# A change to a kernel

A Trainium2 kernel in raw Bass. Each change is traced through the code before it is run; then its result is given, and at the end why.

## The inputs

The reference program's inputs, by name, type and shape:

~~~text
L0_attn_x: float32 [16, 256, 128]
L0_attn_W_qkv: float32 [384, 128]
L0_attn_W_out: float32 [128, 128]
L0_ffn_centroids: float32 [16, 128]
L0_ffn_expert_biases: float32 [16]
L0_ffn_Wr: float32 [16, 128, 128]
L0_ffn_br: float32 [16, 128]
L0_ffn_Ws: float32 [2, 128, 128]
L0_ffn_bs: float32 [2, 128]
L1_attn_ln_gamma: float32 [128]
L1_attn_ln_beta: float32 [128]
L1_attn_w_qkv: float32 [128, 3072]
L1_attn_w_out: float32 [1024, 128]
L1_ffn_w1_w: float32 [512, 128]
L1_ffn_w1_s: float32 [512]
L1_ffn_w2_w: float32 [512, 128]
L1_ffn_w2_s: float32 [512]
L1_ffn_h1_w: float32 [512, 512]
L1_ffn_h1_s: float32 [512]
L1_ffn_h2_w: float32 [512, 512]
L1_ffn_h2_s: float32 [512]
L1_ffn_w3_w: float32 [128, 512]
L1_ffn_w3_s: float32 [128]
~~~

## The kernel

This version passes the check below. Parts that the changes do not touch are left out, as marked.

~~~python
import concourse.bass as bass
from concourse import mybir
from contextlib import ExitStack
def block_kernel(nc, x, w, const, out):
    F32 = mybir.dt.float32
    F32R = mybir.dt.float32r
    U32 = mybir.dt.uint32
    ALU = mybir.AluOpType
    ACT = mybir.ActivationFunctionType
    AX = mybir.AxisListType
    P = 128
    SEQS, LEN, E = x.shape
# ... lines 13 to 32 left out
    with ctx:
# ... lines 34 to 154 left out
        n_xnT = [None, *(sem(f"n_xnT{r}") for r in range(1, 5))]
        v_chain = [None, *(sem(f"v_chain{r}") for r in range(1, 5))]
        p_chain = [None, *(sem(f"p_chain{r}") for r in range(1, 5))]
        def reached(count):
            return max(count, 0) if isinstance(count, int) else count
        def at_most_all(count):
            return min(count, SEQS) if isinstance(count, int) else count
# ... lines 162 to 166 left out
        def i_is(i, *ns):
            return isinstance(i, int) and i in ns
# ... lines 169 to 245 left out
                    if final:
                        ins.then_inc(n_xn[r], 1)
                return piece
            pieces = [*with_aggregate(post_stats), post_apply]
            for k in range(PRE[r]):
                pieces += [*with_aggregate(pre_stats(k)), pre_apply(k)]
            return pieces
        def norm_marks(r):
            return T * ROUNDS[r] + (T if PRE[r] == 2 else 0)
        def rstd_pool(pool, r, i, k):
            wait_apart(pool, n_stats[r], i * ROUNDS[r] + k + 1, s_nhalf, 1)
            nc.gpsimd.tensor_scalar(ve[:, :], mv[:, :, 1], EPS, None, ALU.add).then_inc(p_chain[r], 1)
            pool.wait_ge(p_chain[r], i * ROUNDS[r] + k + 1)
            nc.gpsimd.tensor_tensor(rstd[:, :], ve[:, :], nhalf[:, 0:T], ALU.pow).then_inc(n_rstd[r], 1)
        def residual_pool(pool, r, i):
            pool.wait_ge(n_yn[r], i + 1)
            xs = seq_tiles(X, i)
            nc.gpsimd.tensor_tensor(xs, xs, yn[:, :, :], ALU.add).then_inc(n_x[r], 1)
        def norm_pool(pool, r, i, k):
            rstd_pool(pool, r, i, k)
            if k == 0 and POST[r]:
                residual_pool(pool, r, i)
        def norm_tensor(pe, r, i, NT=NT):
            pe.wait_ge(n_xn[r], i + 1)
            pe.wait_ge(n_xnT[r], reached(i))
            for t in range(T):
                ins = nc.tensor.transpose(NT[:, t * P:(t + 1) * P], xn[:, t, :], ident[:, :])
            ins.then_inc(n_tp[r], 1)
        def norm_scalar(act, r, i, NT=NT):
            act.wait_ge(n_tp[r], i + 1)
            if r == 2:
                ins = nc.scalar.activation(seq_cols(XnT, i), NT, ACT.Identity, bias=gb[:, 1:2], scale=gb[:, 0:1])
            else:
                ins = nc.scalar.activation(seq_cols(XnT, i), NT, ACT.Copy)
            ins.then_inc(n_xnT[r], 1)
        def pool_xT(pool, l, i, p):
            last_use, per_seq = ((a_v, 1), (b_sh, 1))[l]
            pool.wait_ge(last_use, reached(per_seq * (i - 1)))
            if l == MOE and i_is(i, 0, 1):
                pool.wait_ge(a_v, SEQS)
                pool.wait_ge(n_xnT[1], i + 1)
            nc.gpsimd.tensor_copy(xT[:, p, :], seq_cols(XnT, i)).then_inc(x_ready[l], 1)
        carve = carver(la_work, LA_WORK)
        VA, HW = LA_D + 1, 32
        neg = carve(BLK)
        ex = carve(BLK)
        qk = carve(2, BLK)
        qblk = carve(2, LA_PER_GROUP, LEN)
        va = carve(2, T, LA_HEADS * HW)
        at_all = carve(T * LA_GROUPS * LA_PER_GROUP * P)
        at = at_all.rearrange("p (t g j l) -> p t g j l", t=T, g=LA_GROUPS, j=LA_PER_GROUP)
        ktok = carve(P)
        state = carve(LA_HEADS, HW)
        den = carve(LA_HEADS)
        rden = carve(LA_HEADS)
        o = carve(T, E)
        oT = carve(LEN)
        nt = carve(BLK)
        QKB, TB, NB = bank[1], bank[2], bank[3]
        KTB = TB[:, 256:256 + P]
        STB = TB[:, 256:256 + LA_HEADS * VA].rearrange("p (h c) -> p h c", c=VA)
        SC = bank[4:8]
        NH = NB[:, :].rearrange("p (h c) -> p h c", c=HW)
        a_neg, a_exp, a_feat, a_qb, a_va = (
            sem(n) for n in ("a_neg", "a_exp", "a_feat", "a_qb", "a_va"))
        a_s, a_m, a_me, a_ma = (sem(n) for n in ("a_s", "a_m", "a_me", "a_ma"))
        a_kt, a_ktok, a_sg, a_state = (sem(n) for n in ("a_kt", "a_ktok", "a_sg", "a_state"))
        a_nd, a_nt, a_tn, a_den, a_rden, a_o, a_ot, a_oT = (
            sem(n) for n in ("a_nd", "a_nt", "a_tn", "a_den", "a_rden", "a_o", "a_ot", "a_oT"))
        G4 = LA_GROUPS
        GROUP_ROWS = LA_PER_GROUP * LA_D
        def tiles_done(i, t):
            return T * i + t + 1
        def la_qk_tensor(pe, i, p):
            pe.wait_ge(x_ready[LA], i + 1)
            pe.wait_ge(a_feat, reached(i))
            nc.tensor.matmul(QKB[:, 0:LEN], la_qkv[:, 0:E], xT[:, p, :], start=True, stop=True)
            nc.tensor.matmul(QKB[:, LEN:2 * LEN], la_qkv[:, E:2 * E], xT[:, p, :], start=True, stop=True)\
                .then_inc(a_qk, 1)
        def la_v_tensor(pe, i, p):
# ... lines 326 to 332 stand in the diff
            ins.then_inc(a_v, 1)
        def la_feat_vector(dve, i, p, part):
            if part == 0:
                dve.wait_ge(a_qk, i + 1)
                dve.wait_ge(a_exp, reached(i))
                nc.vector.tensor_scalar(neg, QKB[:, :], 0.0, None, ALU.min).then_inc(a_neg, 1)
            else:
                dve.wait_ge(a_exp, i + 1)
                dve.wait_ge(a_nd, reached(T * (i - 1)))
                nc.vector.scalar_tensor_tensor(qk[:, p, :], QKB[:, :], 0.0, ex, ALU.max, ALU.add)\
                    .then_inc(a_feat, 1)
        def la_exp_scalar(act, i):
            act.wait_ge(a_neg, i + 1)
            act.wait_ge(a_feat, reached(i))
            nc.scalar.activation(ex, neg, ACT.Exp).then_inc(a_exp, 1)
        def la_v_scalar(act, i, p):
            act.wait_ge(a_v, i + 1)
            act.wait_ge(a_nd, reached(T * (i - 1)))
            nc.scalar.activation(va[:, p, :, :].rearrange("p t (h c) -> p (t h) c", c=HW)[:, :, 0:LA_D],
                                 TB[:, 0:T * E].rearrange("p (a c) -> p a c", c=LA_D), ACT.Copy)\
                .then_inc(a_va, 1)
        def la_blocks_scalar(act, i, p):
            act.wait_ge(a_feat, i + 1)
            act.wait_ge(a_nd, reached(T * (i - 1)))
            for j in range(LA_PER_GROUP):
                ins = nc.scalar.activation(qblk[:, p, j, :], qk[:, p, 0:LEN], ACT.Copy, scale=hm[:, j:j + 1])
            ins.then_inc(a_qb, 1)
        def la_scores_tensor(pe, i, p, t):
            if t == 0:
                pe.wait_ge(a_qb, i + 1)
            pe.wait_ge(a_m, reached((G4 - 1) * (T * i + t)))
            pe.wait_ge(a_me, reached(T * i + t))
            for g in range(LA_GROUPS):
                rows = slice(g * GROUP_ROWS, (g + 1) * GROUP_ROWS)
                nc.tensor.matmul(SC[g][:, :], qk[rows, p, LEN + t * P:LEN + (t + 1) * P],
                                 qblk[rows, p, :, t * P:(t + 1) * P], start=True, stop=True).then_inc(a_s, 1)
        tri4 = tri[:, :].rearrange("p (o l) -> p o l", o=1).to_broadcast([P, LA_PER_GROUP, P])
        def la_mask_vector(dve, i, t, g):
            dve.wait_ge(a_s, G4 * (T * i + t) + g + 1)
            dve.wait_ge(a_nd, reached(tiles_done(i - 1, t)))
            nc.vector.tensor_tensor(at[:, t, g, :, :], SC[g][:, :].rearrange("p (j l) -> p j l", j=LA_PER_GROUP),
                                    tri4, ALU.mult).then_inc(a_m, 1)
        def la_mask_scalar(act, i, t):
            act.wait_ge(a_s, G4 * (T * i + t) + 1)
            act.wait_ge(a_nd, reached(tiles_done(i - 1, t)))
            nc.scalar.activation(at[:, t, 0, :, :], SC[0][:, :].rearrange("p (j l) -> p j l", j=LA_PER_GROUP), ACT.Copy)\
                .then_inc(a_me, 1)
        def la_mask_pool(pool, i, t):
            wait_apart(pool, a_me, tiles_done(i, t), s_nhalf, 1)
            nc.gpsimd.tensor_tensor(at[:, t, 0, :, :], at[:, t, 0, :, :], tri4, ALU.mult).then_inc(a_ma, 1)
        def la_ktok_tensor(pe, i, p):
            pe.wait_ge(a_va, at_most_all(i + 2))
            pe.wait_ge(a_oT, reached(i))
            pe.wait_ge(a_feat, i + 1)
            nc.tensor.transpose(KTB, qk[:, p, LEN:LEN + P], ident[:, :]).then_inc(a_kt, 1)
        def la_ktok_scalar(act, i):
            act.wait_ge(a_kt, i + 1)
            act.wait_ge(a_sg, reached(i))
            nc.scalar.activation(ktok, KTB, ACT.Copy).then_inc(a_ktok, 1)
        def la_state_tensor(pe, i, p):
            pe.wait_ge(a_ktok, i + 1)
            nc.tensor.matmul(STB, ktok, va[:, p, 0, :].rearrange("p (h c) -> p h c", c=HW)[:, :, 0:VA],
                             start=True, stop=True).then_inc(a_sg, 1)
        def la_state_vector(dve, i):
            dve.wait_ge(a_sg, i + 1)
            dve.wait_ge(a_nd, reached(T * i))
            nc.vector.tensor_tensor(state[:, :, 0:VA], STB, sm[:, :, :], ALU.mult).then_inc(a_state, 1)
        def la_sums_tensor(pe, i, p, t):
            pe.wait_ge(a_o, reached(T * i + t))
            pe.wait_ge(a_va, i + 1)
            if t == 1:
                pe.wait_ge(a_state, i + 1)
                for g in range(LA_GROUPS):
                    nc.tensor.matmul(NB[:, g * P:(g + 1) * P],
                                     state[:, G4 * g:G4 * (g + 1), :].rearrange("p h c -> p (h c)"),
                                     qk[:, p, P:2 * P], start=(g == 0), stop=False)
            pe.wait_ge(a_m, (G4 - 1) * tiles_done(i, t))
            pe.wait_ge(a_ma, tiles_done(i, t))
            for g in range(LA_GROUPS):
                for j in range(LA_PER_GROUP):
# ... lines 413 to 436 left out
        def la_turn_tensor(pe, i):
            pe.wait_ge(a_o, T * (i + 1))
            pe.wait_ge(a_va, at_most_all(i + 3))
# ... lines 440 to 446 left out
        def la_out_tensor(pe, i):
            pe.wait_ge(a_oT, i + 1)
            pe.wait_ge(n_yn[1], reached(i))
            for t in range(T):
                ins = nc.tensor.matmul(Yt[:, t, :], oT[:, t * P:(t + 1) * P], la_out[:, :], start=True, stop=True)
            ins.then_inc(y_ready[LA], 1)
# ... lines 453 to 501 left out
        LA_LAG, LA_TURN_LAG = 2, 3
# ... lines 503 to 691 left out
        def sa_input_pool(pool, i, p):
            pool.wait_ge(n_xnT[2], i + 1)
# ... lines 694 to 791 left out
        def sa_turn_tensor(pe, i, a, j):
            n = i * QUADS + a
            pe.wait_ge(c_pn if j == 0 else c_pna, n + 1 if j == 0 else (QUAD - 1) * n + j)
            more = not i_is(i, SEQS - 1)
            if j == 0:
                if more:
# ... lines 798 to 800 left out
            elif j == 1:
                if more:
# ... lines 803 to 807 left out
            else:
                if more:
# ... lines 810 to 924 left out
        def ffn_input_vector(dve, i):
            dve.wait_ge(n_xnT[3], i + 1)
# ... lines 927 to 984 left out
        def ffn_out_tensor(pe, i):
            pe.wait_ge(d_a2, 2 * (i + 1))
            pe.wait_ge(y_ready[FFN], reached(i))
            if i_is(i, 0):
                pe.wait_ge(n_xnT[3], SEQS)
# ... lines 990 to 1038 left out
        def _(pool):
# ... lines 1040 to 1078 left out
            for i in range(SEQS - LA_LAG, SEQS):
                for k in range(ROUNDS[1]):
                    norm_pool(pool, 1, i, k)
            for i in range(SEQS - LA_LAG, SEQS):
                ffn_excess_pool(pool, i, i % 2)
            pool.wait_ge(n_xnT[1], SEQS)
            moe_far_pool(pool, 0, FAR)
            def moe_step(i, p):
                lag = not i_is(i, 0)
                if lag:
                    rstd_pool(pool, 2, i - 1, 0)
                if not i_is(i, SEQS - 2, SEQS - 1):
                    pool_xT(pool, MOE, i + 2, p)
                if lag:
                    residual_pool(pool, 2, i - 1)
                    rstd_pool(pool, 2, i - 1, 1)
                moe_far_pool(pool, i, 4 + FAR)
                if lag:
                    rstd_pool(pool, 2, i - 1, 2)
                if not i_is(i, SEQS - 1):
                    moe_far_pool(pool, i + 1, FAR)
            over_sequences(pool, moe_step)
            sa_input_pool(pool, 0, 0)
            sa_input_pool(pool, 1, 1)
            for a, kind in FIRST_UNITS:
                if kind == "v":
                    continue
                sa_rope_pool(pool, 0, 0, a, kind)
                if (a, kind) in SA_FIRST_ROUNDS:
                    norm_pool(pool, 2, SEQS - 1, SA_FIRST_ROUNDS.index((a, kind)))
            def sa_step(i, p):
                more = not (i_is(i, SEQS - 1))
                for a in range(QUADS):
                    two = behind(i, 2)
                    if a == 0 and two is not None:
                        rstd_pool(pool, 3, two, 0)
                    if a == 1 and two is not None:
                        residual_pool(pool, 3, two)
                    if a == 2 and two is not None:
                        rstd_pool(pool, 3, two, 1)
                    if a == SA_INPUT_SLOT and not i_is(i, SEQS - 2, SEQS - 1):
                        sa_input_pool(pool, i + 2, p)
                    sa_norm_pool(pool, i, a, 0)
                    if more:
                        sa_rope_pool(pool, i + 1, 1 - p, a, "q")
                    if more:
                        sa_rope_pool(pool, i + 1, 1 - p, a, "k")
            over_sequences(pool, sa_step, 4)
            for i in (SEQS - 2, SEQS - 1):
                for k in range(ROUNDS[3]):
                    norm_pool(pool, 3, i, k)
            def ffn_step(i, p):
                if not (i_is(i, 0)):
                    norm_pool(pool, 4, i - 1, 0)
            over_sequences(pool, ffn_step)
            norm_pool(pool, 4, SEQS - 1, 0)
        @block.vector
        def _(dve):
            chains = [Chain(dve, v_chain[r], n) for r, n in enumerate(
                (norm_marks(0), norm_marks(1), norm_marks(2), norm_marks(3), norm_marks(4)))]
            def run_piece(r, pieces, k, i, p):
                ch = chains[r]
                if k == 0:
                    ch.begin(i)
                ch.i = i
                pieces[k](i, p)
                if k == len(pieces) - 1:
                    ch.end()
            nc.vector.memset(va.rearrange("p a t c -> p (a t c)"), 0.0).then_inc(s_va, 1)
            nc.vector.memset(state.rearrange("p h c -> p (h c)"), 0.0).then_inc(s_va, 1)
            dve.wait_ge(s_va, 2)
            nc.vector.memset(va.rearrange("p a t (h c) -> p (a t h) c", c=HW)[:, :, LA_D:VA], 1.0).then_inc(s_va, 1)
            first_stats_vector(dve, 0)
            for c in range(CHUNKS):
                if c < CHUNKS - 1:
                    first_stats_vector(dve, c + 1)
                first_apply_vector(dve, c)
            dve.wait_ge(s_const, 16 * 7)
            for part in range(2):
                la_feat_vector(dve, 0, 0, part)
# ... lines 1159 to 1164 stand in the diff
                if not i_is(i, 0, 1, 2):
                    run_piece(1, n1, 3, i - LA_TURN_LAG, 1 - p)
# ... lines 1167 to 1182 stand in the diff
                if not i_is(i, 0, 1):
                    run_piece(1, n1, 2, i - LA_LAG, p)
            over_sequences(dve, la_step, 4)
            rch = Chain(dve, b_rch, MOE_ROUTER_MARKS)
            rch.begin(0)
            dve.wait_ge(s_gp, 2)
            for part in range(MOE_EXP_PART):
                moe_router_vector(dve, rch, 0, 0, part)
            dve.wait_ge(s_w[MOE], 16 * 4)
            nc.vector.tensor_tensor(Wsh[:, :], WsT[:, 0, :], WsT[:, 1, :], ALU.add).then_inc(s_wsh, 1)
            dve.wait_ge(s_wsh, 1)
            dve.wait_ge(s_ident, 16)
            nc.vector.scalar_tensor_tensor(Wsh[:, :], Wsh[:, :], 0.5, ident[:, :], ALU.mult, ALU.add).then_inc(s_wsh, 1)
            la_step(SEQS, 0)
            run_piece(1, n1, 3, SEQS - 2, 0)
            for part in range(MOE_EXP_PART, MOE_ROUTER_PARTS):
                moe_router_vector(dve, rch, 0, 0, part)
            rch.end()
            for k in range(len(n1)):
                run_piece(1, n1, k, SEQS - 1, 1)
            moe_low_vector(dve, 0, 0)
            for k in range(FAR):
                moe_scaled_vector(dve, 0, k)
            rch.begin(1)
            for part in range(MOE_EXP_PART):
                moe_router_vector(dve, rch, 1, 1, part)
            n2 = norm_vector(dve, 2, chains[2], moe_y, XPAIRS, fine=True)
            def moe_step(i, p):
                for what, part in MOE_ORDER:
                    if what == "norm" and not i_is(i, 0):
                        run_piece(2, n2, part, i - 1, 1 - p)
                    if what == "early" and not i_is(i, SEQS - 2, SEQS - 1):
                        if part == 0:
                            rch.begin(i + 2)
                        rch.i = i + 2
                        moe_router_vector(dve, rch, i + 2, p, part)
                    if what == "late" and not i_is(i, SEQS - 1):
                        rch.i = i + 1
                        moe_router_vector(dve, rch, i + 1, 1 - p, part)
                    if what == "pair":
                        moe_scaled_vector(dve, i, part)
                    if what == "low" and not i_is(i, SEQS - 1):
                        moe_low_vector(dve, i + 1, 1 - p)
                    if what == "next" and not i_is(i, SEQS - 1):
                        moe_scaled_vector(dve, i + 1, part)
            over_sequences(dve, moe_step)
            for a, kind in FIRST_UNITS:
                if kind == "v":
                    continue
                for part in range(2):
                    sa_rope_vector(dve, 0, a, kind, first_bank(a, kind), part)
                if (a, kind) in SA_FIRST_PIECES:
                    k = SA_FIRST_PIECES.index((a, kind))
                    for piece in ((k // 2 * 3, k // 2 * 3 + 1) if k % 2 == 0 else (k // 2 * 3 + 2,)):
                        run_piece(2, n2, piece, SEQS - 1, 1)
            ffn_row_vector(dve)
            n3 = norm_vector(dve, 3, chains[3], lambda p: ysb, T)
            def sa_step(i, p):
                for a in range(QUADS):
                    last = before(i, p, a)
                    more = not i_is(i, SEQS - 1)
                    for j in range(2):
                        sa_max_vector(dve, i, a, j)
                    if last:
                        for j in range(2, 4):
                            sa_turn_vector(dve, last[0], last[2], j)
                    for j in range(2, 4):
                        sa_max_vector(dve, i, a, j)
                    sa_rec_vector(dve, i, a, 0)
                    if more:
                        for part in range(2):
                            sa_rope_vector(dve, i + 1, a, "q", UB_["q"], part)
                    sa_rec_vector(dve, i, a, 1)
                    if more:
                        for part in range(2):
                            sa_rope_vector(dve, i + 1, a, "k", UB_["k"], part)
                    elif a in EARLY_SLOTS:
                        ffn_weights_vector(dve, EARLY_SLOTS[a])
                    k, back = SA_PIECES[a]
                    of = behind(i, back)
                    if of is not None:
                        run_piece(3, n3, k, of, p if back == 2 else 1 - p)
            over_sequences(dve, sa_step, 4)
            for j in range(2, 4):
                sa_turn_vector(dve, SEQS - 1, QUADS - 1, j)
            for k in range(1, len(n3)):
                run_piece(3, n3, k, SEQS - 2, 0)
            nc.vector.tensor_scalar(s1h[:, :], fs[:, 0, :], 0.5, None, ALU.mult).then_inc(s_fs, 1)
            dve.wait_ge(s_fs, 1)
            nc.vector.tensor_tensor(s12[:, :], s1h[:, :], fs[:, 1, :], ALU.mult).then_inc(s_fs, 1)
            dve.wait_ge(s_fs, 2)
            ffn_input_vector(dve, 0)
            ffn_ternary_vector(dve)
            run_piece(3, n3, 0, SEQS - 1, 1)
            ffn_in_vector(dve, 0)
            run_piece(3, n3, 1, SEQS - 1, 1)
            ffn_weights_vector(dve, range(EARLY, EARLY + HID_T // 2))
            run_piece(3, n3, 2, SEQS - 1, 1)
            ffn_weights_vector(dve, range(EARLY + HID_T // 2, EARLY + HID_T))
            run_piece(3, n3, 3, SEQS - 1, 1)
            n4 = norm_vector(dve, 4, chains[4], lambda p: yf[:, p, :, :])
            def ffn_step(i, p):
                more, behind = not i_is(i, SEQS - 1), not i_is(i, 0)
                if more:
                    ffn_input_vector(dve, i + 1)
                for m in range(2):
                    dve.wait_ge(d_a1, 2 * i + m + 1)
                    if m == 0:
                        dve.wait_ge(d_m2, reached(2 * i))
                    ffn_split_vector(dve, i, m, f1, f1S, d_fhi, d_fs)
                if more:
                    ffn_in_vector(dve, i + 1)
                if behind:
                    ffn_out_vector(dve, i - 1, 1 - p)
                    run_piece(4, n4, 0, i - 1, 1 - p)
                    run_piece(4, n4, 1, i - 1, 1 - p)
            over_sequences(dve, ffn_step)
            ffn_out_vector(dve, SEQS - 1, 1)
            for k in range(len(n4)):
                run_piece(4, n4, k, SEQS - 1, 1)
        @block.scalar
        def _(act):
            for c in range(CHUNKS):
                first_turn_scalar(act, c)
            act.wait_ge(s_va, 3)
            la_exp_scalar(act, 0)
            la_v_scalar(act, 0, 0)
# ... lines 1310 to 1333 stand in the diff
            moe_router_scalar(act, 0, 0)
            la_step(SEQS, 0)
            norm_scalar(act, 1, SEQS - 2, TB[:, 0:LEN])
            moe_gates_scalar(act, 0, 0)
            norm_scalar(act, 1, SEQS - 1, TB[:, 0:LEN])
            act.wait_ge(s_w[SA], 16 * 4)
            moe_far_scalar(act, 0, FAR)
            moe_router_scalar(act, 1, 1)
            for i in range(SEQS - 2, SEQS):
                ffn_excess_scalar(act, i, i % 2)
            def moe_step(i, p):
                more = not i_is(i, SEQS - 1, SEQS)
                if not i_is(i, 0, 1):
                    norm_scalar(act, 2, i - 2)
                if more:
                    moe_gates_scalar(act, i + 1, 1 - p)
                if not i_is(i, SEQS):
                    moe_far_scalar(act, i, 4 + FAR)
                if not i_is(i, SEQS - 2, SEQS - 1, SEQS):
                    moe_router_scalar(act, i + 2, p)
                if more:
                    moe_far_scalar(act, i + 1, FAR)
            over_sequences(act, moe_step, 4)
            moe_step(SEQS, 0)
            for a in range(QUADS):
                sa_v_scalar(act, 0, 0, a, first_bank(a, "v"))
            norm_scalar(act, 2, SEQS - 1)
            def sa_step(i, p):
                for a in range(QUADS):
                    last = before(i, p, a)
                    for j in range(QUAD):
                        sa_exp_scalar(act, i, a, j)
                        if j == 1 and not i_is(i, SEQS - 1):
                            sa_v_scalar(act, i + 1, 1 - p, a, UB_["v"])
                    sa_norm_scalar(act, i, a, 1)
                    if a == SA_NT_SLOT and behind(i, 2) is not None:
                        norm_scalar(act, 3, i - 2, YB[:, 0:LEN])
                    for j in range(2, 4):
                        sa_norm_scalar(act, i, a, j)
                    if a in SA_Y_SLOTS and not i_is(i, 0):
                        sa_out_scalar(act, i - 1, SA_Y_SLOTS.index(a), YB)
                    for j in range(2):
                        sa_turn_scalar(act, i, a, j)
                    if last:
                        sa_pv_scalar(act, *last)
                    if i_is(i, SEQS - 1) and a in EARLY_SLOTS:
                        if a == 0:
                            act.wait_ge(s_w[FFN], 16 * 7)
                            act.wait_ge(c_junit, SEQS * UNITS_S)
                        ffn_weights_scalar(act, EARLY_SLOTS[a])
            over_sequences(act, sa_step, 4)
            sa_pv_scalar(act, SEQS - 1, 1, QUADS - 1)
            for t in range(T):
                sa_out_scalar(act, SEQS - 1, t, SB_[2 + t])
            norm_scalar(act, 3, SEQS - 2, SB_[0][:, 0:LEN])
            act.wait_ge(s_fs, 2)
            ffn_in_scalar(act, 0)
            ffn_weights_scalar(act, range(EARLY, EARLY + HID_T))
            def gelu(i, product, dst, written, done):
                for m in range(2):
                    act.wait_ge(written, 2 * i + m + 1)
                    for k in range(2):
                        ob = 2 * m + k
                        ins = nc.scalar.activation(dst[:, ob, :], HB[m][:, k * LEN:(k + 1) * LEN], ACT.Gelu,
                                                   scale=fs[:, 2 + product, ob:ob + 1])
                    ins.then_inc(done, 1)
            def ffn_step(i, p):
                act.wait_ge(d_fs, reached(2 * i))
                gelu(i, 0, f1, d_m1, d_a1)
                if not (i_is(i, SEQS - 1)):
                    ffn_in_scalar(act, i + 1)
                if i_is(i, 0):
                    norm_scalar(act, 3, SEQS - 1)
                act.wait_ge(d_y, reached(i))
                gelu(i, 1, f2, d_m2, d_a2)
            over_sequences(act, ffn_step)
        @block.tensor
        def _(pe):
            pe.wait_ge(s_ident, 16)
            for c in range(CHUNKS):
                first_turn_tensor(pe, c)
            pe.wait_ge(z_xnT, CHUNKS)
            pe.wait_ge(s_w[LA], 32)
            la_qk_tensor(pe, 0, 0)
            la_v_tensor(pe, 0, 0)
            la_qk_tensor(pe, 1, 1)
            def la_step(i, p):
# ... lines 1421 to 1451 stand in the diff
            moe_router_tensor(pe, 0, 0)
            la_step(SEQS, 0)
            la_out_tensor(pe, SEQS - 1)
            norm_tensor(pe, 1, SEQS - 2, TB)
            moe_gates_tensor(pe, 0, 0)
            norm_tensor(pe, 1, SEQS - 1, TB)
            pe.wait_ge(n_xnT[1], SEQS)
            pe.wait_ge(a_m, (G4 - 1) * T * SEQS)
            pe.wait_ge(a_me, T * SEQS)
            pe.wait_ge(a_o, T * SEQS)
            pe.wait_ge(n_yn[1], SEQS)
            pe.wait_ge(s_wsh, 2)
            pe.wait_ge(s_sel, 1)
            pe.wait_ge(s_brlo, 1)
            for k in range(4):
                moe_spread_tensor(pe, 0, 0, k)
            moe_router_tensor(pe, 1, 1)
            def moe_step(i, p):
                more = not i_is(i, SEQS - 1)
                moe_shared_tensor(pe, i, p)
                for k in range(XPAIRS):
                    moe_pair_tensor(pe, i, p, k)
                    if k < 4:
                        moe_spread_tensor(pe, i, p, k + 4)
                    elif more:
                        moe_spread_tensor(pe, i + 1, 1 - p, k - 4)
                    if k == 0 and not i_is(i, 0, 1):
                        norm_tensor(pe, 2, i - 2)
                    if k == 2 and more:
                        moe_gates_tensor(pe, i + 1, 1 - p)
                    if k == 4 and not i_is(i, SEQS - 2, SEQS - 1):
                        moe_router_tensor(pe, i + 2, p)
            over_sequences(pe, moe_step, 4)
            norm_tensor(pe, 2, SEQS - 2)
            pe.wait_ge(c_w, BLOCKS)
            for a, kind in FIRST_UNITS:
                sa_first_wait(pe, a, kind)
                for p in range(2):
                    if first_bank(a, kind) is YB_M[p]:
                        pe.wait_ge(n_yn[2], SEQS - 1 + p)
                sa_unit_tensor(pe, 0, 0, a, kind, first_bank(a, kind))
            norm_tensor(pe, 2, SEQS - 1)
            pe.wait_ge(c_jv, ROPES)
            pe.wait_ge(c_js, VS)
            pe.wait_ge(n_xnT[2], SEQS)
            def sa_step(i, p):
                for a in range(QUADS):
                    n = i * QUADS + a
                    last = before(i, p, a)
                    more = not i_is(i, SEQS - 1)
                    sa_scores_tensor(pe, i, p, a)
                    if last:
                        for j in range(2, 4):
                            sa_turn_tensor(pe, last[0], last[2], j)
                    if more:
                        pe.wait_ge(c_pta, reached(2 * n))
                        sa_unit_tensor(pe, i + 1, 1 - p, a, "v", UB_["v"])
                    if more:
                        pe.wait_ge(c_ptv, reached(2 * (n - 1) + 1))
                        sa_unit_tensor(pe, i + 1, 1 - p, a, "q", UB_["q"])
                        pe.wait_ge(c_ptv, reached(2 * (n - 1) + 2))
                        sa_unit_tensor(pe, i + 1, 1 - p, a, "k", UB_["k"])
                    if last:
                        for k in range(2):
                            sa_pv_tensor(pe, *last, k)
                    if a in SA_Y_SLOTS and not i_is(i, 0):
                        pe.wait_ge(c_exp, QUAD * n + 3)
                        sa_out_tensor(pe, i - 1, 1 - p, SA_Y_SLOTS.index(a), YB)
                    if a == SA_NT_SLOT and behind(i, 2) is not None:
                        pe.wait_ge(c_exp, QUAD * n + 3)
                        norm_tensor(pe, 3, i - 2, YB)
                    for j in range(2):
                        sa_turn_tensor(pe, i, a, j)
                    if a in SA_Y_SLOTS and not i_is(i, 0):
                        pe.wait_ge(y_ready[SA], T * (i - 1) + SA_Y_SLOTS.index(a) + 1)
                    if a == SA_NT_SLOT and behind(i, 2) is not None:
                        pe.wait_ge(n_xnT[3], i - 1)
            over_sequences(pe, sa_step, 4)
            for j in range(2, 4):
                sa_turn_tensor(pe, SEQS - 1, QUADS - 1, j)
# ... lines 1532 to 1539 left out
            pe.wait_ge(n_xnT[3], SEQS - 1)
# ... lines 1541 to 1631 left out
~~~

## The check

Each version is built for the chip and then run in the instruction-level simulator with its race detector on. The run must end, and the outputs must be finite and agree with the reference within bounds. A version can fail by a data race, a semaphore race, a deadlock, NaN or inf, wrong values, a read of memory that it has not written, or a refusal by the build. The simulator fills memory that was never written with NaN and refuses most reads of bytes that still belong to an earlier tile.

## Change 1, to the kernel above

~~~diff
--- before.py
+++ after.py
@@ -326,7 +326,6 @@
             pe.wait_ge(x_ready[LA], i + 1)
             pe.wait_ge(a_va, reached(i))
             pe.wait_ge(a_state, reached(i - 1))
-            pe.wait_ge(n_xnT[1], reached(i - 3))
             for t in range(T):
                 ins = nc.tensor.matmul(TB[:, t * E:(t + 1) * E], xT[:, p, t * P:(t + 1) * P],
                                        la_qkv[:, 2 * E:3 * E], start=True, stop=True)
@@ -1159,6 +1158,8 @@
             n1 = norm_vector(dve, 1, chains[1], lambda p: Yt)
             def la_step(i, p):
                 more, live = not i_is(i, SEQS - 1, SEQS), not i_is(i, SEQS)
+                if more:
+                    la_feat_vector(dve, i + 1, 1 - p, 0)
                 if not i_is(i, 0):
                     la_state_vector(dve, i - 1)
                     la_divide_vector(dve, i - 1, 0)
@@ -1167,16 +1168,14 @@
                 if live:
                     for g in range(1, LA_GROUPS):
                         la_mask_vector(dve, i, 0, g)
+                if more:
+                    la_feat_vector(dve, i + 1, 1 - p, 1)
                 if not i_is(i, 0, 1):
                     run_piece(1, n1, 0, i - LA_LAG, p)
-                if more:
-                    la_feat_vector(dve, i + 1, 1 - p, 0)
                 if not i_is(i, 0):
                     la_divide_vector(dve, i - 1, 1)
                 if not i_is(i, 0, 1):
                     run_piece(1, n1, 1, i - LA_LAG, p)
-                if more:
-                    la_feat_vector(dve, i + 1, 1 - p, 1)
                 if live:
                     for g in range(1, LA_GROUPS):
                         la_mask_vector(dve, i, 1, g)
@@ -1310,24 +1309,25 @@
             la_blocks_scalar(act, 0, 0)
             def la_step(i, p):
                 more, live = not i_is(i, SEQS - 1, SEQS), not i_is(i, SEQS)
+                if more:
+                    la_exp_scalar(act, i + 1)
                 if live:
                     la_mask_scalar(act, i, 0)
+                if more:
+                    la_v_scalar(act, i + 1, 1 - p)
                 if not i_is(i, 0):
                     la_sums_scalar(act, i - 1, 1)
                 if not i_is(i, 0, 1, 2):
                     norm_scalar(act, 1, i - LA_TURN_LAG, TB[:, 0:LEN])
                 if more:
-                    la_v_scalar(act, i + 1, 1 - p)
-                    la_exp_scalar(act, i + 1)
+                    la_blocks_scalar(act, i + 1, 1 - p)
                 if live:
                     la_mask_scalar(act, i, 1)
                 if not i_is(i, 0):
                     la_turn_scalar(act, i - 1)
-                if more:
-                    la_blocks_scalar(act, i + 1, 1 - p)
                 if live:
+                    la_ktok_scalar(act, i)
                     la_sums_scalar(act, i, 0)
-                    la_ktok_scalar(act, i)
                 if not i_is(i, 0, 1, 2):
                     ffn_excess_scalar(act, i - LA_LAG - 1, 1 - p)
             over_sequences(act, la_step, 4)
@@ -1421,31 +1421,31 @@
                 more, live = not i_is(i, SEQS - 1, SEQS), not i_is(i, SEQS)
                 if live:
                     la_scores_tensor(pe, i, p, 0)
-                if not i_is(i, 0, 1):
-                    la_out_tensor(pe, i - 2)
+                if more:
+                    la_v_tensor(pe, i + 1, 1 - p)
                 if not i_is(i, 0):
                     la_sums_tensor(pe, i - 1, 1 - p, 1)
                 if not i_is(i, 0, 1, 2):
+                    pe.wait_ge(a_va, at_most_all(i + 2))
                     pe.wait_ge(a_state, i)
                     norm_tensor(pe, 1, i - LA_TURN_LAG, TB)
-                if more:
-                    la_v_tensor(pe, i + 1, 1 - p)
+                if not i_is(i, 0, 1):
+                    la_out_tensor(pe, i - 2)
                 if not i_is(i, 0):
                     la_back_tensor(pe, i - 1, 1)
                 if live:
                     la_scores_tensor(pe, i, p, 1)
-                if i_is(i, SEQS - 1, SEQS):
-                    pe.wait_ge(n_xnT[1], i - LA_TURN_LAG + 1)
                 if not i_is(i, 0):
+                    pe.wait_ge(n_xnT[1], reached(i - LA_TURN_LAG + 1))
                     la_turn_tensor(pe, i - 1)
                 if live:
                     la_sums_tensor(pe, i, p, 0)
+                    la_ktok_tensor(pe, i, p)
                 if not i_is(i, SEQS - 2, SEQS - 1, SEQS):
                     la_qk_tensor(pe, i + 2, p)
                 if live:
-                    la_ktok_tensor(pe, i, p)
+                    la_state_tensor(pe, i, p)
                     la_back_tensor(pe, i, 0)
-                    la_state_tensor(pe, i, p)
             over_sequences(pe, la_step, 4)
             pe.wait_ge(s_w[MOE], 16 * 4)
             pe.wait_ge(a_feat, SEQS)
~~~

### Trace

1. Hunks in order.
- `la_v_tensor` loses its wait on `n_xnT[1]` (bank TB).
- DVE `la_step`: feat part 0 moves to the front, part 1 to just after the tile-0 masks (`neg`, `qk`, QKB).
- ACT: order becomes exp, mask 0, v, sums(i-1,1), norm, blocks, mask 1, turn, ktok, sums(i,0).
- PE: v(i+1) comes right after scores(i,0). norm gains an `a_va` wait, out(i-2) follows norm, and an `n_xnT[1]` wait precedes every turn. ktok precedes qk; state precedes back(i,0).

2. Does the removed wait expose TB columns 0:256? norm writes `TB`, and `norm_scalar` reads `TB[:, 0:LEN]`. v(i+1) is preceded by step i-1, which ran norm(i-4) and then `pe.wait_ge(n_xnT[1], reached(i - LA_TURN_LAG + 1))`, there equal to i-3. That count is met when `norm_scalar(i-4)` has finished. At i=5: norm(1) ran in step 4, and that step waited for 2. v(6) is covered.

3. Other printed TB readers before v(i+1): v(i) is read by `la_v_scalar`, closed by `a_va >= i+1`. STB of i-1 is closed by `a_state >= i`, and KTB of i-1 by `a_ktok` before the state matmul. The Trainium skill's PSUM page faults different engines on one bank and quadrant even at disjoint columns, so all of these are needed. All are present.

4. norm(i-3) now follows v(i+1). `pe.wait_ge(a_va, at_most_all(i + 2))` asks that `la_v_scalar(i+1)` has finished; at i=SEQS-1 and SEQS it is capped at SEQS. `a_state >= i` covers STB.

5. turn(i-1) has an `a_va` wait for i+2, and its destination is in left-out lines. If it is TB, norm's reader is closed by the new `n_xnT[1]` wait, and STB by the `a_state` wait of v(i+1), or of norm in steps SEQS-1 and SEQS. ktok(i) waits `a_oT >= i`, after turn's copy. state(i) waits `a_ktok`. Tail: `la_out(SEQS-1)` waits `a_oT >= SEQS` before norm(SEQS-2).

6. Can feat part 0 at the head of DVE step i hang? It needs `a_qk >= i+2`. At i=0, qk(1) is in the prologue. At i=4, qk(5) is in PE step 3, behind turn(2), sums(3,0) and ktok(3). These need divide(2,1), the masks of tile (3,0), `a_va >= 5` and `a_feat >= 5`, all from DVE or ACT step 3. `xT(5)` is a Pool job whose printed wait is `a_v >= 4`; Pool's loop order is left out. No cycle appears.

7. ACT exp(i+1) needs `a_neg >= i+2`, from the first DVE item, and `a_feat >= i+1` from the previous step. feat part 1 needs `a_nd >= 2i`, signalled by sums(i-1,1). That matmul group waits on state(i-1) and divide(i-1,0), both ahead of part 1 on DVE. v(i+1), ahead of it on PE, needs only step i-1 results plus `a_state >= i`. No cycle.

8. ACT v(i+1) waits `a_v` and `a_nd >= 2i`; sums(i-1,1) asks only `a_va >= i`, so no loop. norm_scalar needs norm(i-3), whose `a_va` is met by the ACT item ahead of it and whose `n_xn` comes from DVE piece 3, before the masks. blocks(i+1) needs feat part 1, which needs no later ACT item. mask(i,1) needs scores(i,1), after back(i-1,1), fed by sums_scalar(i-1,1) ahead on ACT.

9. out(i-2) after norm: DVE piece 0 waits for it, yet nothing in norm(i-3) needs piece 0 of step i. out's `n_yn[1] >= i-2` is from step i-1. `oT` is rewritten only after turn(i-1), still later on PE.

10. Buffers: `neg` is guarded by `a_exp >= i+1`, `ex` by `a_feat >= i+1`. `qk`, `qblk` and `va` slot 1-p are guarded by `a_nd >= 2i`; the skill says matmuls complete in program order, so ktok(i-1) and state(i-1) are covered. QKB is rewritten only after `a_feat >= i+2`.

11. ktok then qk then state: ACT ktok(i) now precedes sums(i,0). It needs `a_kt`, behind sums(i,0) on PE, which needs masks already issued and `a_o >= 2i`. back(i,0) after state needs `a_ktok`, then sums_scalar. Consistent order.

12. No fault follows from the printed lines. The riskiest access is v(i+1) writing TB, closed by the `n_xnT[1]` wait before turn in the preceding step. The unseen Pool loop and turn body leave some doubt. The forecast is a pass.

Verdict before the run: it passes the check (chance of passing: 84 in 100).

### Result

The version passed the check. It also gave the right result on a Trainium2 chip.

## Why change 1 passed

A near version deadlocked:

~~~text
DeadlockException: Deadlock detected!
simulate(): machine quiescent with 20 timeline(s) still parked — deadlock:
  Core 0: PE waits for ACT, ACT waits for PE.
  The program has branches, so an instruction said to be still to come may never run.
  Core 0: PE is stuck at I-6921 (Matmult, kernel.py:331): n_xnT1 (Sem154) is 0 and must be >= 1. ACT I-4558 (Activation, kernel.py:279) would add 1, but comes 4 instructions after I-4552, whe
~~~

From that version to this one:

~~~diff
--- before.py
+++ after.py
@@ -327,5 +327,4 @@
             pe.wait_ge(a_va, reached(i))
             pe.wait_ge(a_state, reached(i - 1))
-            pe.wait_ge(n_xnT[1], reached(i - 3))
             for t in range(T):
                 ins = nc.tensor.matmul(TB[:, t * E:(t + 1) * E], xT[:, p, t * P:(t + 1) * P],
@@ -1429,4 +1428,5 @@
                 if not i_is(i, 0, 1, 2):
                     pe.wait_ge(a_va, at_most_all(i + 2))
+                    pe.wait_ge(a_state, i)
                     norm_tensor(pe, 1, i - LA_TURN_LAG, TB)
                 if not i_is(i, 0, 1):
~~~

The place most easily broken is bank `TB`, which `la_v_tensor`, `norm_tensor`, ktok and state share. PE now issues v(i+1) ahead of norm(i-3).

The old line `pe.wait_ge(n_xnT[1], reached(i - 3))`, called with i+1, asks for i-2. That count is reached only by `norm_scalar(i-3)`, fed by the norm that now stands behind v(i+1) on the same queue. At i=3, v(4) asks for 1 while norm(0) is still to come.

The near version shows this: PE is stuck at a Matmult (likely v(4)), "n_xnT1 (Sem154) is 0 and must be >= 1", and the ACT increment lies behind an instruction that waits on PE. In the kernel before the change, norm(i-3) preceded v(i+1), so the wait could be met.

With that wait removed, the preceding step's `pe.wait_ge(n_xnT[1], reached(i - LA_TURN_LAG + 1))`, equal there to i-3, covers `norm_scalar(i-4)`. In the other direction `pe.wait_ge(a_va, at_most_all(i + 2))` keeps norm(i-3) behind the read of v(i+1).

The added `pe.wait_ge(a_state, i)` repeats a bound already met: `la_sums_tensor(pe, i - 1, 1 - p, 1)` waits for `a_state` at i. The rule, that a wait must not depend on work behind it on its own in-order queue, comes from the code and the message.

The trace in hindsight. The forecast was right. Steps 2 and 4 decided it: the counts i-3 and i+2 recompute correctly. Step 6 is false in "all from DVE or ACT step 3": sums(3,0) also waits `a_ma`, which `la_mask_pool` raises on Pool. Step 7 holds: v(i+1) also waits `x_ready[LA]` at i+2, but qk(i+1) had already waited on PE for that count in step i-1, or in the prologue at i=0. Step 8's "asks only `a_va >= i`" is true of the `a_va` count alone: sums(i-1,1) also waits `a_o`, `a_state`, `a_m` and `a_ma`. Neither omission makes a cycle. Step 5 credits the norm wait in the last two steps; sums(i-1,1) had already waited for it. Steps 5, 6, 7 and 9 lean on left-out lines (turn's body, Pool's loop, `a_nd` and `n_yn` increments). The result settles those doubts for this run: no deadlock or race there.

To carry over. When a PE block moves ahead of another that shares its PSUM bank, recompute every wait inside the moved block: a count fed by work now behind it deadlocks, and the reuse needs a count that earlier work supplies.
